# A change to a kernel

A Trainium2 kernel in raw Bass. Each change is traced through the code before it is run; then its result is given, and at the end why.

## The inputs

From the reference program:

~~~python
kernel_name = 'mk_prb_d2_jaxref_r4_9a1ab1'
~~~

The reference program's inputs, by name, type and shape:

~~~text
L0_attn_x: float32 [4, 1024, 256]
L0_attn_Wq: float32 [256, 256]
L0_attn_Wk: float32 [256, 256]
L0_attn_Wv: float32 [256, 256]
L0_ffn_Wr: float32 [256, 8]
L0_ffn_br: float32 [8]
L0_ffn_W1: float32 [8, 256, 1024]
L0_ffn_b1: float32 [8, 1024]
L0_ffn_W2: float32 [8, 1024, 256]
L0_ffn_b2: float32 [8, 256]
L1_attn_W_qkv: float32 [256, 768]
L1_attn_W_out: float32 [256, 256]
L1_ffn_W_r: float32 [256, 256]
L1_ffn_W_k: float32 [256, 256]
L1_ffn_W_v: float32 [256, 256]
L1_ffn_mu_r: float32 [256]
L1_ffn_mu_k: float32 [256]
~~~

## The kernel

This version passes the check below. Parts that the changes do not touch are left out, as marked.

~~~python
from contextlib import ExitStack
import concourse.bass as bass
from concourse import mybir
F32 = mybir.dt.float32
F32R = mybir.dt.float32r
BF16 = mybir.dt.bfloat16
I32 = mybir.dt.int32
U32 = mybir.dt.uint32
ALU = mybir.AluOpType
ACT = mybir.ActivationFunctionType
X = mybir.AxisListType.X
ds = bass.ds
P = 128
# ... lines 14 to 20 left out
        self.B, self.T, self.D = x.shape
        self.E, _, self.H = W1.shape
        self.N = self.B * self.T
        self.DC = self.D // P
        self.HC = self.H // P
        self.BT = self.T // P
# ... lines 27 to 33 left out
    def sb(name, shape, dt=F32):
        return ctx.enter_context(nc.sbuf_tensor(name, shape, dt))
    s.x_acc = sb("x_acc", [P, s.NT * s.D])
    s.ident = sb("ident", [P, P])
# ... lines 38 to 42 left out
    s.ps = ctx.enter_context(nc.psum_tensor("ps", [P, 8, 512], F32))
def norm_route_attend(nc, s, x, Wq, Wk, Wv, Wr, br, b1, xn_rows, dispatched):
    B, BT, NT, D, DC, E, K, T, M, MT = s.B, s.BT, s.NT, s.D, s.DC, s.E, s.K, s.T, s.M, s.MT
    ps = s.ps
    with ExitStack() as ctx:
        def sb(name, shape, dt=F32):
            return ctx.enter_context(nc.sbuf_tensor(name, shape, dt))
        def sem(name):
            return ctx.enter_context(nc.semaphore(name))
        xnT = sb("xnT", [P, DC, s.N])
        xn = sb("xn", [P, 2, BT, D])
        xh, xl = sb("xh", [P, DC, T], F32R), sb("xl", [P, DC, T], F32R)
# ... lines 55 to 62 left out
        earlier, ones = sb("earlier", [P, P]), sb("ones", [P, P])
# ... lines 64 to 78 left out
        x_loaded = [sem(f"x_loaded{b}") for b in range(B)]
        w_loaded, small_loaded = sem("w_loaded"), sem("small_loaded")
        const_ready, zero_ready, zero_filled = sem("const_ready"), sem("zero_ready"), sem("zero_filled")
        wh_ready, wl_ready = sem("wh_ready"), sem("wl_ready")
        b1_turned, b1_ready = sem("b1_turned"), sem("b1_ready")
        stats_done, mv_done, std_done, rstd_done, xn_ready = (sem(n) for n in (
            "stats_done", "mv_done", "std_done", "rstd_done", "xn_ready"))
        xn_stored = [sem(f"xn_stored{u}") for u in range(2)]
        turned, xnT_ready, lgT_mm, lgT_ready, lg_turned, lg_ready = (sem(n) for n in (
            "turned", "xnT_ready", "lgT_mm", "lgT_ready", "lg_turned", "lg_ready"))
        step, passed = sem("step"), sem("passed")
        centered, exp_done, picked, counted, routed = (sem(n) for n in (
            "centered", "exp_done", "picked", "counted", "routed"))
        row_loaded = [sem(f"row_loaded{u}") for u in range(4)]
        slot_staged = sem("slot_staged")
        scattered = [sem(f"scattered{u}") for u in range(4)]
        xh_ready, xl_ready, proj_mm, proj_hi, proj_lo = (sem(n) for n in (
            "xh_ready", "xl_ready", "proj_mm", "proj_hi", "proj_lo"))
        score_mm, max_done, prob_ready, prob_turned, pT_hi, pT_lo, pv_mm, inv_done, attended = (sem(n) for n in (
# ... lines 98 to 108 left out
        def _(sp):
# ... lines 110 to 125 left out
            sp.dma_start(dispatched.rearrange("(p n) d -> p n d", p=P),
                         zero[:, :].unsqueeze(1).to_broadcast([P, nz, D])).then_inc(zero_filled, 16)
# ... lines 128 to 138 left out
        def _(pool):
            pool.memset(zero[:, :], 0.0).then_inc(zero_ready, 1)
            pool.memset(s.ident[:, :], 0.0).then_inc(const_ready, 1)
            pool.memset(ident_b[:, :], 0.0).then_inc(const_ready, 1)
            pool.memset(above[:, :], 0.0).then_inc(const_ready, 1)
            pool.memset(earlier[:, :], 1.0).then_inc(const_ready, 1)
            pool.memset(ones[:, :], 1.0).then_inc(const_ready, 1)
            pool.memset(s.eps[:, :], EPS).then_inc(const_ready, 1)
            pool.iota(tile_no[:, :], [[1, MT + 1]], base=0, channel_multiplier=0,
                      allow_small_or_imprecise_dtypes=True).then_inc(const_ready, 1)
            pool.iota(rank8[:, :], [[-1, E]], base=E, channel_multiplier=0,
                      allow_small_or_imprecise_dtypes=True).then_inc(const_ready, 1)
            pool.wait_ge(const_ready, 8)
            for m in (s.ident, ident_b):
                pool.affine_select(out=m[:, :], in_=m[:, :], compare_op=ALU.not_equal, fill=1.0, base=0,
                                   pattern=[[-1, P]], channel_multiplier=1).then_inc(const_ready, 1)
            pool.affine_select(out=above[:, :], in_=above[:, :], compare_op=ALU.is_ge, fill=MASKED, base=0,
                               pattern=[[-1, P]], channel_multiplier=1).then_inc(const_ready, 1)
            pool.affine_select(out=earlier[:, :], in_=earlier[:, :], compare_op=ALU.is_gt, fill=0.0, base=0,
                               pattern=[[1, P]], channel_multiplier=-1).then_inc(const_ready, 1)
# ... lines 159 to 177 left out
        def _(pe):
            pe.wait_ge(const_ready, 12)
            pe.wait_ge(small_loaded, 48)
            pe.transpose(ps[:, 7, 0:E * s.HC], b1r[:, :], s.ident[0:E * s.HC, 0:E * s.HC]).then_inc(b1_turned, 1)
            def turn_tokens(b):
                pe.wait_ge(xn_ready, b + 1)
                for q in range(4):
                    c, half = q // 2, q % 2
                    if b > 0:
                        pe.wait_ge(xnT_ready, 4 * b - 3 + q)
                    for i in range(4):
                        mm = pe.transpose(ps[:, q, i * P:(i + 1) * P],
                                          xn[:, b % 2, half * 4 + i, c * P:(c + 1) * P], s.ident[:, :])
                    mm.then_inc(turned, 1)
            def route(b):
                pe.wait_ge(xnT_ready, 4 * b + 4)
                if b > 0:
                    pe.wait_ge(lgT_ready, b)
                for half in range(2):
                    for c in range(DC):
                        at = b * T + half * 512
                        mm = pe.matmul(ps[0:E, 4 + half, :], wr[:, c, :], xnT[:, c, at:at + 512],
                                       start=(c == 0), stop=(c == DC - 1))
                mm.then_inc(lgT_mm, 1)
            def turn_logits(b):
# ... lines 203 to 205 left out
                for i in range(BT):
                    mm = pe.transpose(ps[:, 6, i * E:(i + 1) * E], lgT[:, b % 2, i * P:(i + 1) * P],
                                      s.ident[0:E, 0:E])
                mm.then_inc(lg_turned, 1)
# ... lines 210 to 220 left out
            def project(b, results):
                for n in results:
# ... lines 223 to 225 left out
                    if n < 2 * DC * 2:
                        w, m, half = n // 4, n // 2 % 2, n % 2
                        for c in range(DC):
                            mm = three(bank, wh[:, w, c, m * P:(m + 1) * P], wl[:, w, c, m * P:(m + 1) * P],
                                       xh[:, c, half * 512:(half + 1) * 512], xl[:, c, half * 512:(half + 1) * 512],
                                       c == 0, c == DC - 1)
                    else:
                        for j in range(2):
                            i = 2 * (n - 8) + j
                            for c in range(DC):
                                mm = three(bank[:, j * D:(j + 1) * D], xh[:, c, i * P:(i + 1) * P],
                                           xl[:, c, i * P:(i + 1) * P], wh[:, 2, c, :], wl[:, 2, c, :],
                                           c == 0, c == DC - 1)
                    mm.then_inc(proj_mm, 1)
            pe.wait_ge(wl_ready, 1)
            pe.wait_ge(xl_ready, 1)
# ... lines 242 to 245 left out
            def attend(b, last):
                def scores(a):
# ... lines 248 to 251 left out
                    for h in range((L + 511) // 512):
                        w = min(512, L - 512 * h)
                        bank = ps[:, 2 * (a % 2) + h, 0:w]
                        for c in range(DC):
                            qs, ks = slice(i * P, i * P + P), slice(512 * h, 512 * h + w)
                            mm = three(bank, qkh[:, 0, c, qs], qkl[:, 0, c, qs], qkh[:, 1, c, ks], qkl[:, 1, c, ks],
                                       c == 0, False)
                    mm = pe.matmul(bank[:, w - P:w], ident_b[:, :], above[:, :], start=False, stop=True,
                                   skip_group_check=True)
                    mm.then_inc(score_mm, 1)
                def turn(a):
# ... lines 263 to 265 left out
                    for j in range(ORDER[a] + 1):
                        mm = pe.transpose(ps[:, 4 + j // 4, (j % 4) * P:(j % 4 + 1) * P],
                                          prob[:, a % 2, j * P:(j + 1) * P], s.ident[:, :])
                    mm.then_inc(prob_turned, 1)
                def values(a):
# ... lines 271 to 273 left out
                    for j in range(i + 1):
                        mm = three(ps[:, 6 + a % 2, 0:D], pTh[:, a % 2, j], pTl[:, a % 2, j], vh[:, j, :], vl[:, j, :],
                                   j == 0, j == i)
                    mm.then_inc(pv_mm, 1)
# ... lines 278 to 284 left out
                if not last:
                    pe.wait_ge(xl_ready, b + 2)
# ... lines 287 to 289 left out
                if not last:
# ... lines 291 to 293 left out
        def _(act):
            act.wait_ge(b1_turned, 1)
            act.activation(s.b1T[:, :], ps[:, 7, 0:E * s.HC], ACT.Copy).then_inc(b1_ready, 1)
            act.wait_ge(const_ready, 12)
            act.wait_ge(small_loaded, 48)
            def deviation(b):
                act.wait_ge(mv_done, b + 1)
                at = slice(b * BT, (b + 1) * BT)
                act.activation(std[:, at], mv[:, at, 1], ACT.Sqrt, bias=s.eps[:, 0:1]).then_inc(std_done, 1)
            deviation(0)
            for n in range(B + 2):
                if n + 1 < B:
                    deviation(n + 1)
                if n < B:
                    for q in range(4):
                        act.wait_ge(turned, 4 * n + q + 1)
                        at = n * T + q % 2 * 512
                        act.activation(xnT[:, q // 2, at:at + 512], ps[:, q, :], ACT.Copy).then_inc(xnT_ready, 1)
# ... lines 312 to 317 left out
                if n > 1:
                    act.wait_ge(lg_turned, n - 1)
                    at = (n - 2) * BT * E
                    act.activation(logits[:, at:at + BT * E], ps[:, 6, 0:BT * E], ACT.Copy).then_inc(lg_ready, 1)
                if n == B:
                    act.wait_ge(w_loaded, 48)
                    act.activation(wh[:, :, :, :], w3[:, :, :, :], ACT.Copy).then_inc(wh_ready, 1)
                    act.activation(xh[:, :, :], xnT[:, :, 0:T], ACT.Copy).then_inc(xh_ready, 1)
            def project_hi(b, results):
                for n in results:
                    act.wait_ge(proj_mm, NPROJ * b + n + 1)
                    if n < 8:
                        act.activation(qkh[:, n // 4, n // 2 % 2, n % 2 * 512:(n % 2 + 1) * 512], ps[:, n % 4, :],
                                       ACT.Copy, scale=D ** -0.5 if n < 4 else 1.0).then_inc(proj_hi, 1)
                    else:
                        act.activation(vh[:, 2 * (n - 8):2 * (n - 8) + 2, :],
                                       ps[:, n % 4, :].rearrange("p (j d) -> p j d", j=2), ACT.Copy
# ... lines 335 to 339 left out
            def attend(b, last):
# ... lines 341 to 347 left out
                def turned_hi(a):
# ... lines 349 to 351 left out
                    act.activation(pTh[:, a % 2, 0:ORDER[a] + 1, :].rearrange("p j q -> p (j q)"),
                                   ps[:, 4:6, :].rearrange("p h k -> p (h k)")[:, 0:L], ACT.Copy).then_inc(pT_hi, 1)
                softmax(0)
                for a in range(BT):
                    if a + 1 < BT:
                        softmax(a + 1)
                    if a == 4 and not last:
                        act.activation(xh[:, :, :], xnT[:, :, ds((b + 1) * T, T)], ACT.Copy).then_inc(xh_ready, 1)
                    turned_hi(a)
                if not last:
# ... lines 362 to 364 left out
        def _(dve):
            V = nc.vector
            dve.sem_inc(attended, 2)
            dve.wait_ge(const_ready, 12)
# ... lines 369 to 377 left out
            def normalize(b):
                dve.wait_ge(std_done, b + 1)
                at = slice(b * BT, (b + 1) * BT)
# ... lines 381 to 385 left out
                for i in range(BT):
                    t = b * BT + i
                    op = V.tensor_scalar(xn[:, b % 2, i, :], x_tile(t), mv[:, t, 0:1], rstd[:, t:t + 1],
                                         ALU.subtract, ALU.mult)
# ... lines 390 to 400 left out
            def per_tile(a):
                return a.unsqueeze(2).to_broadcast([P, NT, E])
            def per_expert(a):
                return a.unsqueeze(1).to_broadcast([P, NT, E])
            def project_lo(b, results):
                for n in results:
                    dve.wait_ge(proj_hi, NPROJ * b + n + 1)
                    if n < 8:
                        at = (slice(None), n // 4, n // 2 % 2, slice(n % 2 * 512, (n % 2 + 1) * 512))
                        V.scalar_tensor_tensor(qkl[at], ps[:, n % 4, :], D ** -0.5 if n < 4 else 1.0,
                                               qkh[at].bitcast(F32), ALU.mult, ALU.subtract).then_inc(proj_lo, 1)
                    else:
                        at = (slice(None), slice(2 * (n - 8), 2 * (n - 8) + 2), slice(None))
                        V.tensor_tensor(vl[at], ps[:, n % 4, :].rearrange("p (j d) -> p j d", j=2),
                                        vh[at].bitcast(F32), ALU.subtract).then_inc(proj_lo, 1)
            dve.wait_ge(wh_ready, 1)
            V.tensor_tensor(wl[:, :, :, :], w3[:, :, :, :], wh[:, :, :, :].bitcast(F32), ALU.subtract
                            ).then_inc(wl_ready, 1)
            dve.wait_ge(xh_ready, 1)
            V.tensor_tensor(xl[:, :, :], xnT[:, :, 0:T], xh[:, :, :].bitcast(F32), ALU.subtract).then_inc(xl_ready, 1)
# ... lines 421 to 423 left out
            V.tensor_tensor(R[0], lg, per_tile(col[:, 0, :]), ALU.subtract).then_inc(centered, 1)
# ... lines 425 to 427 left out
            then(V.tensor_tensor(R[2], R[1], per_tile(col[:, 2, :]), ALU.mult))
            def pick(p, best, one_hot, scratch, key):
                then(V.tensor_reduce(best, p, X, ALU.max))
                then(V.tensor_tensor(scratch, p, per_tile(best), ALU.is_equal))
                then(V.tensor_tensor(scratch, scratch, per_expert(rank8[:, :]), ALU.mult))
# ... lines 433 to 437 left out
            then(V.scalar_tensor_tensor(R[1], R[3], -4.0, R[2], ALU.mult, ALU.add))
# ... lines 439 to 444 left out
            then(V.tensor_tensor(gv[:, :, 0], col[:, 3, :], col[:, 7, :], ALU.mult))
            then(V.tensor_tensor(gv[:, :, 1], col[:, 5, :], col[:, 7, :], ALU.mult))
# ... lines 447 to 450 left out
            for e in range(E):
                op = V.tensor_tensor_scan(R[5][:, :, e], col[:, 0, :], total[:, :, e], 0.0, ALU.mult, ALU.add)
            then(op)
            then(V.tensor_tensor(R[7], R[5], total, ALU.subtract))
# ... lines 455 to 458 left out
            then(V.tensor_tensor_scan(expert_row[:, 2, :], expert_row[:, 1, :], expert_row[:, 0, :], 0.0,
                                      ALU.mult, ALU.add))
            then(V.tensor_tensor(expert_row[:, 3, :], expert_row[:, 2, :], expert_row[:, 0, :], ALU.subtract))
            then(V.tensor_scalar(expert_row[:, 4, :], expert_row[:, 3, :], float(M), None, ALU.mult))
# ... lines 463 to 466 left out
            for k in range(K):
                then(V.tensor_tensor(R[0], R[7], R[3 + k], ALU.mult))
                then(V.tensor_reduce(col[:, 1, :], R[0], X, ALU.add))
                then(V.tensor_copy(sv[:, :, k], col[:, 1, :]))
            then(V.tensor_tensor(cmp[:, :, :], tile_no[:, :].unsqueeze(2).to_broadcast([P, MT + 1, E - 1]),
                                 expert_row[:, 2, 0:E - 1].unsqueeze(1).to_broadcast([P, MT + 1, E - 1]), ALU.is_ge))
            then(V.tensor_reduce(cnt[:, :], cmp[:, :, :], X, ALU.add))
            V.tensor_copy(s.tile_expert[:, :], cnt[:, :]).then_inc(routed, 1)
            def attend(b, last):
# ... lines 476 to 481 left out
                def turned_lo(a):
                    dve.wait_ge(pT_hi, BT * b + a + 1)
                    n = ORDER[a] + 1
                    V.tensor_tensor(pTl[:, a % 2, 0:n, :].rearrange("p j q -> p (j q)"),
                                    ps[:, 4:6, :].rearrange("p h k -> p (h k)")[:, 0:n * P],
                                    pTh[:, a % 2, 0:n, :].rearrange("p j q -> p (j q)").bitcast(F32),
                                    ALU.subtract).then_inc(pT_lo, 1)
                def add_attention(a):
# ... lines 490 to 493 left out
                    V.scalar_tensor_tensor(x_tile(b * BT + i), ps[:, 6 + a % 2, 0:D], row_inv[:, i:i + 1],
                                           x_tile(b * BT + i), ALU.mult, ALU.add).then_inc(attended, 1)
                row_max(0)
                for a in range(BT):
                    if a + 1 < BT:
                        row_max(a + 1)
                    if a == 5 and not last:
                        dve.wait_ge(xh_ready, b + 2)
                        V.tensor_tensor(xl[:, :, :], xnT[:, :, ds((b + 1) * T, T)], xh[:, :, :].bitcast(F32),
                                        ALU.subtract).then_inc(xl_ready, 1)
                    turned_lo(a)
                    if 0 < a < BT - 1:
                        add_attention(a - 1)
                if not last:
# ... lines 508 to 510 left out
                if not last:
                    project_lo(b + 1, range(8, NPROJ))
            sequences(dve, attend)
def experts(nc, s, W1, W2, b2, dispatched, expert_out):
    D, DC, E, H, HC, M, MT = s.D, s.DC, s.E, s.H, s.HC, s.M, s.MT
    MS = M // P
    NQ = HC // 2
    ps = s.ps
    with ExitStack() as ctx:
        def sb(name, shape, dt=F32):
            return ctx.enter_context(nc.sbuf_tensor(name, shape, dt))
        def sem(name):
            return ctx.enter_context(nc.semaphore(name))
# ... lines 524 to 532 left out
        b2_loaded, passed = sem("b2_loaded"), sem("passed")
        rows_loaded = [sem(f"rows_loaded{u}") for u in range(2)]
        w1_loaded = [sem(f"w1_loaded{u}") for u in range(2)]
        w2_loaded = [sem(f"w2_loaded{u}") for u in range(2)]
        y_stored = [sem(f"y_stored{u}") for u in range(2)]
        w1_hi, w1_lo, w2_hi, w2_lo = sem("w1_hi"), sem("w1_lo"), sem("w2_hi"), sem("w2_lo")
        rows_turned, xT_hi, xT_lo = sem("rows_turned"), sem("xT_hi"), sem("xT_lo")
        up_mm, relu_done, h_hi, h_lo, down_mm, y_done = (sem(n) for n in (
# ... lines 541 to 603 left out
        def _(pe):
            def three(out, ah, al, bh, bl, start, stop):
                pe.matmul(out, ah, bh, start=start, stop=False, skip_group_check=True)
                pe.matmul(out, ah, bl, start=False, stop=False, skip_group_check=True)
                return pe.matmul(out, al, bh, start=False, stop=stop, skip_group_check=True)
            def turn_rows(g, u):
                pe.wait_ge(rows_loaded[u], 16 * g + 16)
                for c in range(DC):
                    for part in range(MS):
                        mm = pe.transpose(ps[:, 6, c * M + part * P:c * M + (part + 1) * P],
                                          rows[:, u, part, c * P:(c + 1) * P], s.ident[:, :])
                mm.then_inc(rows_turned, 1)
            turn_rows(0, 0)
            def body(g, u):
                j = 2 * g + u
                pe.wait_ge(xT_lo, j + 1)
                for q in range(NQ):
                    pe.wait_ge(w1_lo, NQ * j + q + 1)
                    for k in (2 * q, 2 * q + 1):
                        for c in range(DC):
                            ws = slice(k * P, (k + 1) * P)
                            mm = three(ps[:, q, (k % 2) * M:(k % 2 + 1) * M], w1h[:, u, c, ws], w1l[:, u, c, ws],
                                       xTh[:, c, :], xTl[:, c, :], c == 0, c == DC - 1)
                    mm.then_inc(up_mm, 1)
# ... lines 628 to 631 left out
                for k in range(HC):
# ... lines 633 to 635 left out
                    for part in range(MS):
                        bank = 5 if part else 4
                        rs = slice(part * P, (part + 1) * P)
                        mm = three(ps[:, bank, 0:D], hh[:, k, rs], hl[:, k, rs], w2h[:, u, k, :], w2l[:, u, k, :],
                                   k == 0, k == HC - 1)
                mm.then_inc(down_mm, 1)
            tiles(pe, body)
        @block.scalar
        def _(act):
            def split(g, u, q):
                at = (slice(None), u, slice(None), slice(q * H // NQ, (q + 1) * H // NQ))
                act.activation(w1h[at], w1raw[at], ACT.Copy).then_inc(w1_hi, 1)
            def turned_hi(g, u):
                act.wait_ge(rows_turned, 2 * g + u + 1)
                act.activation(xTh[:, :, :], ps[:, 6, :].rearrange("p (c m) -> p c m", c=DC), ACT.Copy
# ... lines 651 to 655 left out
            def body(g, u):
# ... lines 657 to 659 left out
                for q in range(NQ):
# ... lines 661 to 666 left out
                    act.activation(hh[:, 2 * q:2 * q + 2, :], h32[:, 2 * q:2 * q + 2, :], ACT.Copy).then_inc(h_hi, 1)
# ... lines 668 to 675 left out
        def _(dve):
            V = nc.vector
            def split1(g, u, q):
                dve.wait_ge(w1_hi, NQ * (2 * g + u) + q + 1)
                at = (slice(None), u, slice(None), slice(q * H // NQ, (q + 1) * H // NQ))
                V.tensor_tensor(w1l[at], w1raw[at], w1h[at].bitcast(F32), ALU.subtract).then_inc(w1_lo, 1)
            def split2(g, u, q):
                dve.wait_ge(w2_hi, NQ * (2 * g + u) + q + 1)
                at = (slice(None), u, slice(2 * q, 2 * q + 2), slice(None))
                V.tensor_tensor(w2l[at], w2raw[at], w2h[at].bitcast(F32), ALU.subtract).then_inc(w2_lo, 1)
            def turned_lo(g, u):
                dve.wait_ge(xT_hi, 2 * g + u + 1)
                V.tensor_tensor(xTl[:, :, :], ps[:, 6, :].rearrange("p (c m) -> p c m", c=DC),
                                xTh[:, :, :].bitcast(F32), ALU.subtract).then_inc(xT_lo, 1)
            turned_lo(0, 0)
# ... lines 691 to 695 left out
            def body(g, u):
# ... lines 697 to 699 left out
                for q in range(NQ):
                    dve.wait_ge(h_hi, NQ * j + q + 1)
                    at = (slice(None), slice(2 * q, 2 * q + 2), slice(None))
                    V.tensor_tensor(hl[at], h32[at], hh[at].bitcast(F32), ALU.subtract).then_inc(h_lo, 1)
# ... lines 704 to 706 left out
                if not is_last(g, u):
                    turned_lo(ng, nu)
# ... lines 709 to 715 left out
def combine_and_layer1(nc, s, expert_out, W_qkv, W_out, W_r, W_k, W_v, mu_r, mu_k, rope_cos, rope_sin, out):
    B, BT, D, DC, T, K = s.B, s.BT, s.D, s.DC, s.T, s.K
    HD = rope_cos.shape[1]
    HP = P // HD
    NG = BT // 2
    LOADS = 2 + 3 + 2 * DC + 2
    HB = T // 2
    ps = s.ps
    with ExitStack() as ctx:
        def sb(name, shape, dt=F32):
            return ctx.enter_context(nc.sbuf_tensor(name, shape, dt))
        def sem(name):
            return ctx.enter_context(nc.semaphore(name))
        picked_rows, slot_now = sb("picked_rows", [P, 4, K, D]), sb("slot_again", [P, 4, K], U32)
        stats, mv = sb("stats1", [P, BT, 6]), sb("mv1", [P, BT, 2])
        std, rstd, shift = sb("std1", [P, BT]), sb("rstd1", [P, BT]), sb("shift1", [P, BT])
        xn = sb("xn1", [P, BT, D])
        xnT = sb("xnT1", [P, DC, T + 1])
        step_T = sb("step_T", [P, DC, T])
        xrT, xkT = sb("xrT", [P, DC, T]), sb("xkT", [P, DC, T])
# ... lines 736 to 750 stand in the diff
        gathered = [sem(f"gathered{u}") for u in range(4)]
        stats_done, mv_done, std_done, rstd_done, shift_done, xn_ready = (sem(n) for n in (
            "stats_done1", "mv_done1", "std_done1", "rstd_done1", "shift_done1", "xn_ready1"))
        turned, xnT_ready, step_ready, mixed = sem("turned1"), sem("xnT_ready1"), sem("step_ready"), sem("mixed")
        qkv_mm, qkv_out, rotated, straight_done, summed, clipped, exp_done, feat_done = (sem(n) for n in (
            "qkv_mm", "qkv_out", "rotated", "straight_done", "summed", "clipped", "exp_done1", "feat_done"))
# ... lines 757 to 763 stand in the diff
        def pair_of_tiles(bank):
            return bank.rearrange("p (j d) -> p j d", j=2)
        def sequences(eng, body):
            with eng.Fori(0, B - 1) as b:
                body(b, False)
            body(B - 1, True)
        block = ctx.enter_context(nc.Block())
        @block.sync
        def _(sp):
            def feature_rows(w):
                return w.rearrange("(c p) e -> p c e", p=P)
            sp.dma_start(wqkv[:, :, :], feature_rows(W_qkv)).then_inc(loaded, 16)
            sp.dma_start(wout[:, :, :], feature_rows(W_out)).then_inc(loaded, 16)
            for n, w in enumerate((W_r, W_k, W_v)):
                sp.dma_start(wraw[:, n], feature_rows(w)).then_inc(loaded, 16)
            for n, m in enumerate((mu_r, mu_k)):
                for c in range(DC):
                    sp.dma_start(mu[:, n, c:c + 1], m[c * P:(c + 1) * P].rearrange("(p a) -> p a", a=1)
                                 ).then_inc(loaded, 16)
            sp.dma_start(cos[:, :, :], rope_cos.rearrange("(i p) f -> p i f", p=P)).then_inc(loaded, 16)
            sp.dma_start(sin[:, :, :], rope_sin.rearrange("(i p) f -> p i f", p=P)).then_inc(loaded, 16)
            with sp.Fori(0, B) as b:
                sp.wait_ge(final, NG * b + NG)
# ... lines 787 to 790 left out
        def _(pool):
            pool.memset(same_head[:, :], 1.0).then_inc(const_ready, 1)
            pool.memset(xnT[:, :, 0:1], 0.0).then_inc(const_ready, 1)
            pool.memset(v1[:, :, :, P:P + 1], 1.0).then_inc(const_ready, 1)
            heads = same_head[:, :].rearrange("p (h f) -> p h f", f=HD)
            pool.wait_ge(const_ready, 3)
            pool.affine_select(out=heads, in_=heads, compare_op=ALU.is_ge, fill=0.0, base=0,
                               pattern=[[-HD, HP], [0, HD]], channel_multiplier=1).then_inc(const_ready, 1)
# ... lines 799 to 804 stand in the diff
                    if not (isinstance(b, int) and b == 0 and i < 4):
                        hold(pool, combined, 2 * b + i // 4, passed)
                    pool.tensor_copy(slot_now[:, u, :], s.slots[:, ds(K * t, K)]).then_inc(slot_staged, 1)
                    hold(pool, slot_staged, t + 1, passed)
                    for k in range(K):
                        pool.indirect_dma_start(out=picked_rows[:, u, k, :], out_offset=None, in_=expert_out,
# ... lines 811 to 813 left out
            def body(b, last):
                hold(pool, xnT_ready, 4 * b + 4, passed)
                pool.tensor_tensor(step_T[:, :, :], xnT[:, :, 1:T + 1], xnT[:, :, 0:T], ALU.subtract
                                   ).then_inc(step_ready, 1)
                for n in range(NG):
                    hold(pool, qkv_out, NG * b + n + 1, passed)
                    src = qk[:, n % 2].rearrange("p j (h f) -> p j h f", f=HD)
                    dst = rot[:, n % 2].rearrange("p j (h f) -> p j h f", f=HD)
                    for half in range(2):
                        to = slice(half * HD // 2, (half + 1) * HD // 2)
                        fro = slice((1 - half) * HD // 2, (2 - half) * HD // 2)
                        table = sin[:, 2 * n:2 * n + 2, to].unsqueeze(2).to_broadcast([P, 2, 2 * D // HD, HD // 2])
                        op = pool.tensor_tensor(dst[:, :, :, to], src[:, :, :, fro], table, ALU.mult)
                    op.then_inc(rotated, 1)
                if not last:
                    gather(b + 1)
                for n in range(NG):
                    hold(pool, out_added, NG * b + n + 1 + NG, passed)
# ... lines 832 to 834 left out
            pool.wait_ge(loaded, 16 * LOADS)
            sequences(pool, body)
        @block.tensor
        def _(pe):
            pe.wait_ge(loaded, 16 * LOADS)
            for n in range(3):
                for c in range(DC):
                    for d in range(DC):
                        mm = pe.transpose(ps[:, 4 + n, c * D + d * P:c * D + (d + 1) * P],
# ... lines 844 to 849 stand in the diff
                    half, c = q // 2, q % 2
                    for i in range(4):
                        mm = pe.transpose(ps[:, q, i * P:(i + 1) * P], xn[:, half * 4 + i, c * P:(c + 1) * P],
                                          s.ident[:, :])
                    mm.then_inc(turned, 1)
# ... lines 855 to 860 stand in the diff
                return slice(h * HB, (h + 1) * HB)
            def body(b, last):
# ... lines 863 to 878 stand in the diff
                for n in range(4):
                    m, h = n // 2, n % 2
                    product(ps[:, n, :], lambda c: wT[:, 1, c, tile_of(m)], lambda c: xkT[:, c, half_of(h)]
                            ).then_inc(k_mm, 1)
                pe.wait_ge(qkv_out, NG * b + 4)
                for n in range(NG):
                    for j in range(2):
                        mm = product(ps[:, 4 + n, j * D:(j + 1) * D], lambda c: xrT[:, c, tile_of(2 * n + j)],
                                     lambda c: wT[:, 0, c, :])
                    mm.then_inc(r_mm, 1)
                pe.wait_ge(feat_done, NG * b + NG + 2)
                pe.wait_ge(k_out, 4 * b + 4)
                for n in range(4):
                    c, h = n // 2, n % 2
                    for i in range(4):
                        mm = pe.transpose(ps[:, n, tile_of(i)], feat[:, 4 * h + i, tile_of(c)], s.ident[:, :])
                    mm.then_inc(qT_mm, 1)
                pe.wait_ge(gate_ready, NG * b + 2)
                for c in range(DC):
                    for i in range(BT):
                        mm = pe.matmul(ps[:, 4 + c, 0:P + 1], feat[:, i, D + c * P:D + (c + 1) * P], v1[:, i, c, :],
                                       start=(i == 0), stop=(i == BT - 1))
                mm.then_inc(kv_mm, 1)
                pe.wait_ge(squared, 4 * b + 4)
                pe.wait_ge(gate_ready, NG * b + NG)
                for n in range(NG):
                    if n == 2:
                        pe.wait_ge(qT_ready, 4 * b + 2)
                    for j in range(2):
                        mm = product(ps[:, (6 + n) % 8, j * D:(j + 1) * D], lambda c: act_k[:, c, tile_of(2 * n + j)],
                                     lambda c: wT[:, 2, c, :])
# ... lines 910 to 938 stand in the diff
                act.wait_ge(shift_done, b + 1)
                for i in range(BT):
                    op = act.activation(xn[:, i, :], x_tile(b * BT + i), ACT.Identity, bias=shift[:, i:i + 1],
                                        scale=rstd[:, i:i + 1])
                op.then_inc(xn_ready, 1)
# ... lines 944 to 949 stand in the diff
            normed(0)
            turned_out(0)
            def body(b, last):
                def features(n):
                    act.wait_ge(clipped, NG * b + n + 1)
                    act.activation(qk[:, n % 2], qk[:, n % 2], ACT.Exp).then_inc(exp_done, 1)
                for n in range(NG):
                    act.wait_ge(qkv_mm, NG * b + n + 1)
                    act.wait_ge(feat_done, NG * b + n + 1)
                    for j in range(2):
                        bank = ps[:, (4 + 3 * n + j) % 8, :]
                        act.activation(qk[:, n % 2, j, 0:D], bank[:, 0:D], ACT.Copy, scale=HD ** -0.5)
                        act.activation(qk[:, n % 2, j, D:2 * D], bank[:, D:2 * D], ACT.Copy)
                    act.activation(v1[:, 2 * n:2 * n + 2, :, 0:P],
                                   ps[:, (6 + 3 * n) % 8, :].rearrange("p (j c f) -> p j c f", j=2, c=DC), ACT.Copy
# ... lines 965 to 967 left out
                features(NG - 1)
                for n in range(4):
                    act.wait_ge(k_mm, 4 * b + n + 1)
                    m, h = n // 2, n % 2
                    act.activation(act_k[:, m, h * HB:(h + 1) * HB], ps[:, n, :], ACT.Relu).then_inc(k_out, 1)
                act.wait_ge(rotated, NG * b + NG)
                for n in range(NG):
                    act.wait_ge(r_mm, NG * b + n + 1)
                    act.activation(gate[:, 2 * n:2 * n + 2, :], pair_of_tiles(ps[:, 4 + n, :]), ACT.Sigmoid
                                   ).then_inc(gate_ready, 1)
                for n in range(4):
                    act.wait_ge(qT_mm, 4 * b + n + 1)
                    c, h = n // 2, n % 2
# ... lines 981 to 986 stand in the diff
        @block.vector
        def _(dve):
            V = nc.vector
# ... lines 990 to 996 stand in the diff
                        for u in range(4):
                            t = b * BT + 4 * h + u
                            if k == 0:
                                dve.wait_ge(gathered[u], 32 * (2 * b + h + 1))
                            op = V.scalar_tensor_tensor(x_tile(t), picked_rows[:, u, k, :],
                                                        s.gates[:, ds(K * t + k, 1)], x_tile(t), ALU.mult, ALU.add)
# ... lines 1003 to 1011 left out
                for i in range(BT):
                    op = V.bn_aggr(mv[:, i, :], stats[:, i, :])
                op.then_inc(mv_done, 1)
                dve.wait_ge(std_done, b + 1)
                V.reciprocal(rstd[:, :], std[:, :]).then_inc(rstd_done, 1)
                dve.wait_ge(rstd_done, b + 1)
# ... lines 1018 to 1023 stand in the diff
                    for c in range(DC):
                        op = V.scalar_tensor_tensor(dst[:, c, :], step_T[:, c, :], mu[:, n, c:c + 1], xnT[:, c, 0:T],
                                                    ALU.mult, ALU.add)
                op.then_inc(mixed, 1)
                for n in range(NG):
                    dve.wait_ge(qkv_out, NG * b + n + 1)
                    a = straight[:, n % 2]
                    V.tensor_tensor(a.rearrange("p j (h f) -> p j h f", f=HD),
                                    qk[:, n % 2].rearrange("p j (h f) -> p j h f", f=HD),
                                    cos[:, 2 * n:2 * n + 2, :].unsqueeze(2).to_broadcast([P, 2, 2 * D // HD, HD]),
                                    ALU.mult).then_inc(straight_done, 1)
                    dve.wait_ge(straight_done, NG * b + n + 1)
                    dve.wait_ge(rotated, NG * b + n + 1)
                    V.tensor_tensor(a, a, rot[:, n % 2], ALU.add).then_inc(summed, 1)
                    dve.wait_ge(summed, NG * b + n + 1)
                    V.tensor_scalar(qk[:, n % 2], a, 0.0, None, ALU.min).then_inc(clipped, 1)
                    dve.wait_ge(exp_done, NG * b + n + 1)
                    V.scalar_tensor_tensor(feat[:, 2 * n:2 * n + 2, :], a, 0.0, qk[:, n % 2], ALU.max, ALU.add
                                           ).then_inc(feat_done, 1)
                for n in range(4):
                    dve.wait_ge(k_out, 4 * b + n + 1)
                    m, h = n // 2, n % 2
                    at = act_k[:, m, h * HB:(h + 1) * HB]
                    V.tensor_tensor(at, at, at, ALU.mult).then_inc(squared, 1)
                if not last:
# ... lines 1049 to 1075 stand in the diff
    xn_rows = nc.dram_tensor("xn_rows", [s.N, s.D], F32, kind="Internal").ap()
    dispatched = nc.dram_tensor("dispatched", [s.MT * s.M, s.D], F32, kind="Internal").ap()
    expert_out = nc.dram_tensor("expert_out", [s.MT * s.M, s.D], F32, kind="Internal").ap()
    with ExitStack() as ctx:
        s.ctx = ctx
        constants(nc, s)
        norm_route_attend(nc, s, t["L0_attn_x"], t["L0_attn_Wq"], t["L0_attn_Wk"], t["L0_attn_Wv"],
# ... lines 1083 to 1091 left out
def _rope_tables(T, D):
# ... lines 1093 to 1095 left out
    freqs = (_np.arange(T, dtype=_np.float32)[:, None] * inv.astype(_np.float32)[None, :]).astype(_np.float32)
# ... lines 1097 to 1099 left out
def kernel(**inputs):
# ... lines 1101 to 1104 left out
    _, T, D = inputs["L0_attn_x"].shape
    cos, sin = _rope_tables(T, D)
# ... lines 1107 to 1115 left out
~~~

## The check

Each version is built for the chip and then run in the instruction-level simulator with its race detector on. The run must end, and the outputs must be finite and agree with the reference within bounds. A version can fail by a data race, a semaphore race, a deadlock, NaN or inf, wrong values, a read of memory that it has not written, or a refusal by the build. The simulator fills memory that was never written with NaN and refuses most reads of bytes that still belong to an earlier tile.

## Change 1, to the kernel above

~~~diff
--- before.py
+++ after.py
@@ -736,15 +736,22 @@
         qk, rot, straight = sb("qk", [P, 2, 2, 2 * D]), sb("rot", [P, 2, 2, 2 * D]), sb("straight", [P, 2, 2, 2 * D])
         feat = sb("feat", [P, BT, 2 * D])
         v1 = sb("v1", [P, BT, DC, P + 1])
-        qT, oT, act_k = sb("qT", [P, DC, T]), sb("oT", [P, DC, T]), sb("act_k", [P, DC, T])
+        oT = sb("oT", [P, DC, T])
+        qT, act_k = xkT, step_T
         gate = sb("gate", [P, BT, D])
-        kv, ksum = sb("kv", [P, DC, P]), sb("ksum", [P, DC, P])
-        same_head = sb("same_head", [P, P])
-        wqkv, wout = sb("wqkv", [P, DC, 3 * D]), sb("wout", [P, DC, D])
-        wraw, wT = sb("wraw", [P, 3, DC, D]), sb("wT", [P, 3, DC, D])
+        kv = sb("kv", [P, DC, P + HP])
+        att = sb("att", [P, BT, D])
+        same_head, head_of = sb("same_head", [P, P]), sb("head_of", [P, HP])
+        wout = sb("wout", [P, DC, D])
+        wqkv = rot[:, :, :, :].rearrange("p a b d -> p (a b d)")[:, 0:DC * 3 * D].rearrange("p (c e) -> p c e", c=DC)
+        wraw = straight[:, :, :, :].rearrange("p a b d -> p (a b d)")[:, 0:3 * DC * D].rearrange(
+            "p (n c e) -> p n c e", n=3, c=DC)
+        wqkvh, wqkvl = sb("wqkvh", [P, DC, 3 * D], F32R), sb("wqkvl", [P, DC, 3 * D], F32R)
+        xh, xl = sb("xh1", [P, DC, T], F32R), sb("xl1", [P, DC, T], F32R)
+        wT = sb("wT", [P, 3, DC, D])
         mu = sb("mu", [P, 2, DC])
         cos, sin = sb("cos", [P, BT, HD]), sb("sin", [P, BT, HD])
-        den = sb("den", [P, 2, HB])
+        den = sb("den", [P, 2, 2, DC, HP])
         loaded, const_ready, weights_turned, weights_ready, passed = (sem(n) for n in (
             "loaded", "const_ready1", "weights_turned", "weights_ready", "passed1"))
         slot_staged, first_added, combined = sem("slot_staged1"), sem("first_added"), sem("combined")
@@ -757,7 +764,9 @@
         k_mm, k_out, squared, r_mm, gate_ready = (sem(n) for n in ("k_mm", "k_out", "squared", "r_mm", "gate_ready"))
         qT_mm, qT_ready, kv_mm, kv_ready, v_mm, gated = (sem(n) for n in (
             "qT_mm", "qT_ready", "kv_mm", "kv_ready", "v_mm", "gated"))
-        nd_mm, den_clipped, den_inv, oT_ready = (sem(n) for n in ("nd_mm", "den_clipped", "den_inv", "oT_ready"))
+        nd_mm, den_clipped, den_inv, att_ready, att_turned, oT_ready = (sem(n) for n in (
+            "nd_mm", "den_clipped", "den_inv", "att_ready", "att_turned", "oT_ready"))
+        wh_ready, wl_ready, xh_ready, xl_ready = (sem(n) for n in ("wh_ready1", "wl_ready1", "xh_ready1", "xl_ready1"))
         out_mm, out_added, final, stored = (sem(n) for n in ("out_mm", "out_added", "final", "stored"))
         def x_tile(t, n=1):
             return s.x_acc[:, ds(t * D, n * D)]
@@ -799,6 +808,8 @@
             pool.wait_ge(const_ready, 4)
             pool.affine_select(out=heads, in_=heads, compare_op=ALU.is_gt, fill=0.0, base=HD,
                                pattern=[[HD, HP], [0, HD]], channel_multiplier=-1).then_inc(const_ready, 1)
+            pool.wait_ge(const_ready, 5)
+            pool.tensor_copy(head_of[:, :], heads[:, :, 0]).then_inc(const_ready, 1)
             def gather(b):
                 for i in range(BT):
                     t, u = b * BT + i, i % 4
@@ -844,6 +855,7 @@
                                           wraw[:, n, d, c * P:(c + 1) * P], s.ident[:, :])
             mm.then_inc(weights_turned, 1)
             pe.wait_ge(weights_ready, 1)
+            pe.wait_ge(wl_ready, 1)
             def turn(b):
                 hold(pe, xn_ready, b + 1, passed)
                 for q in range(4):
@@ -855,6 +867,12 @@
             def product(dst, lhsT, rhs):
                 pe.matmul(dst, lhsT(0), rhs(0), start=True, stop=False)
                 return pe.matmul(dst, lhsT(1), rhs(1), start=False, stop=True)
+            def product_of_parts(dst, ah, al, bh, bl):
+                for c in range(DC):
+                    pe.matmul(dst, ah(c), bh(c), start=(c == 0), stop=False)
+                    pe.matmul(dst, ah(c), bl(c), start=False, stop=False)
+                    mm = pe.matmul(dst, al(c), bh(c), start=False, stop=(c == DC - 1))
+                return mm
             def tile_of(i):
                 return slice(i * P, (i + 1) * P)
             def half_of(h):
@@ -863,16 +881,16 @@
                 pe.wait_ge(out_added, NG * b + NG)
                 for n in range(NG):
                     if n % 2 == 0:
-                        pe.wait_ge(xnT_ready, 4 * b + 2 + n)
+                        pe.wait_ge(xl_ready, 4 * b + 2 + n)
                     if n >= 2:
                         pe.wait_ge(qkv_out, NG * b + n - 1)
                     for j in range(2):
                         i = 2 * n + j
-                        def lhsT(c, i=i):
-                            return xnT[:, c, 1 + i * P:1 + (i + 1) * P]
-                        product(ps[:, (4 + 3 * n + j) % 8, :], lhsT, lambda c: wqkv[:, c, 0:2 * D])
-                        mm = product(ps[:, (6 + 3 * n) % 8, j * D:(j + 1) * D], lhsT,
-                                     lambda c: wqkv[:, c, 2 * D:3 * D])
+                        ah, al = (lambda c: xh[:, c, tile_of(i)]), (lambda c: xl[:, c, tile_of(i)])
+                        product_of_parts(ps[:, (4 + 3 * n + j) % 8, :], ah, al,
+                                         lambda c: wqkvh[:, c, 0:2 * D], lambda c: wqkvl[:, c, 0:2 * D])
+                        mm = product_of_parts(ps[:, (6 + 3 * n) % 8, j * D:(j + 1) * D], ah, al,
+                                              lambda c: wqkvh[:, c, 2 * D:3 * D], lambda c: wqkvl[:, c, 2 * D:3 * D])
                     mm.then_inc(qkv_mm, 1)
                 pe.wait_ge(mixed, b + 1)
                 pe.wait_ge(qkv_out, NG * b + 3)
@@ -910,29 +928,40 @@
                     mm.then_inc(v_mm, 1)
                 pe.wait_ge(qT_ready, 4 * b + 4)
                 pe.wait_ge(kv_ready, b + 1)
-                for n in range(4):
-                    h, c = n // 2, n % 2
-                    if n >= 2:
-                        pe.wait_ge(gated, NG * b + 2 * (n - 1))
-                    pe.matmul(ps[:, (2 + 2 * n) % 8, :], kv[:, c, :], qT[:, c, half_of(h)], start=True, stop=True)
-                    pe.matmul(ps[:, (3 + 2 * n) % 8, :], ksum[:, c, :], qT[:, c, half_of(h)], start=True, stop=True
-                              ).then_inc(nd_mm, 1)
-                for n in range(NG):
-                    pe.wait_ge(oT_ready, 4 * b + (2 if n < 2 else 4))
-                    for j in range(2):
-                        mm = product(ps[:, 4 + n, j * D:(j + 1) * D], lambda c: oT[:, c, tile_of(2 * n + j)],
-                                     lambda c: wout[:, c, :])
-                    mm.then_inc(out_mm, 1)
+                for i in range(BT):
+                    if i in (4, 6):
+                        pe.wait_ge(gated, NG * b + i - 2)
+                    for c in range(DC):
+                        mm = pe.matmul(ps[:, (2 + i) % 8, c * (P + HP):(c + 1) * (P + HP)], qT[:, c, tile_of(i)],
+                                       kv[:, c, :], start=True, stop=True)
+                    if i % 2:
+                        mm.then_inc(nd_mm, 1)
+                for h in range(2):
+                    pe.wait_ge(att_ready, NG * b + 2 * (h + 1))
+                    if h:
+                        pe.wait_ge(oT_ready, 4 * b + 2)
+                    for c in range(DC):
+                        for i in range(4):
+                            mm = pe.transpose(ps[:, 2 + c, tile_of(i)], att[:, 4 * h + i, tile_of(c)], s.ident[:, :])
+                        mm.then_inc(att_turned, 1)
+                    pe.wait_ge(oT_ready, 4 * b + 2 * (h + 1))
+                    for n in (2 * h, 2 * h + 1):
+                        for j in range(2):
+                            mm = product(ps[:, 4 + n, j * D:(j + 1) * D], lambda c: oT[:, c, tile_of(2 * n + j)],
+                                         lambda c: wout[:, c, :])
+                        mm.then_inc(out_mm, 1)
                 if not last:
                     turn(b + 1)
             turn(0)
             sequences(pe, body)
         @block.scalar
         def _(act):
+            act.wait_ge(loaded, 16 * LOADS)
+            act.activation(wqkvh[:, :, :], wqkv[:, :, :], ACT.Copy).then_inc(wh_ready, 1)
             act.wait_ge(weights_turned, 1)
             act.activation(wT[:, :, :, :].rearrange("p n c d -> p n (c d)"), ps[:, 4:7, :], ACT.Copy
                            ).then_inc(weights_ready, 1)
-            act.wait_ge(const_ready, 5)
+            act.wait_ge(const_ready, 6)
             def normed(b):
                 act.wait_ge(mv_done, b + 1)
                 act.activation(std[:, :], mv[:, :, 1], ACT.Sqrt, bias=s.eps[:, 0:1]).then_inc(std_done, 1)
@@ -944,6 +973,9 @@
             def turned_out(b):
                 for q in range(4):
                     act.wait_ge(turned, 4 * b + q + 1)
+                    h, c = q // 2, q % 2
+                    act.activation(xh[:, c, h * HB:(h + 1) * HB], ps[:, q, :], ACT.Copy).then_inc(xh_ready, 1)
+                for q in range(4):
                     h, c = q // 2, q % 2
                     act.activation(xnT[:, c, 1 + h * HB:1 + (h + 1) * HB], ps[:, q, :], ACT.Copy
                                    ).then_inc(xnT_ready, 1)
@@ -981,6 +1013,11 @@
                     act.activation(qT[:, c, h * HB:(h + 1) * HB], ps[:, n, :], ACT.Copy).then_inc(qT_ready, 1)
                 if not last:
                     normed(b + 1)
+                for m in range(4):
+                    h, c = m // 2, m % 2
+                    act.wait_ge(att_turned, 4 * b + m + 1)
+                    act.activation(oT[:, c, h * HB:(h + 1) * HB], ps[:, 2 + c, :], ACT.Copy).then_inc(oT_ready, 1)
+                if not last:
                     act.wait_ge(mixed, b + 1)
                     turned_out(b + 1)
             sequences(act, body)
@@ -990,7 +1027,16 @@
             dve.sem_inc(feat_done, 2)
             dve.sem_inc(out_added, NG)
             dve.wait_ge(loaded, 16 * LOADS)
-            dve.wait_ge(const_ready, 5)
+            dve.wait_ge(const_ready, 6)
+            dve.wait_ge(wh_ready, 1)
+            V.tensor_tensor(wqkvl[:, :, :], wqkv[:, :, :], wqkvh[:, :, :].bitcast(F32), ALU.subtract
+                            ).then_inc(wl_ready, 1)
+            def turned_lo(b):
+                for q in range(4):
+                    dve.wait_ge(xh_ready, 4 * b + q + 1)
+                    h, c = q // 2, q % 2
+                    V.tensor_tensor(xl[:, c, h * HB:(h + 1) * HB], ps[:, q, :],
+                                    xh[:, c, h * HB:(h + 1) * HB].bitcast(F32), ALU.subtract).then_inc(xl_ready, 1)
             def combine(b):
                 for h in range(2):
                     for k in range(K):
@@ -1018,6 +1064,7 @@
                 V.scalar_tensor_tensor(shift[:, :], mv[:, :, 0], -1.0, rstd[:, :], ALU.mult, ALU.mult
                                        ).then_inc(shift_done, 1)
             combine(0)
+            turned_lo(0)
             def body(b, last):
                 dve.wait_ge(step_ready, b + 1)
                 for n, dst in enumerate((xrT, xkT)):
@@ -1049,27 +1096,32 @@
                     combine(b + 1)
                 dve.wait_ge(kv_mm, b + 1)
                 for c in range(DC):
-                    V.tensor_tensor(kv[:, c, :], ps[:, 4 + c, 0:P], same_head[:, :], ALU.mult)
-                    op = V.tensor_scalar(ksum[:, c, :], same_head[:, :], ps[:, 4 + c, P:P + 1], None, ALU.mult)
+                    V.tensor_tensor(kv[:, c, 0:P], ps[:, 4 + c, 0:P], same_head[:, :], ALU.mult)
+                    op = V.tensor_scalar(kv[:, c, P:P + HP], head_of[:, :], ps[:, 4 + c, P:P + 1], None, ALU.mult)
                 op.then_inc(kv_ready, 1)
                 for n in range(NG):
                     dve.wait_ge(v_mm, NG * b + n + 1)
                     at = gate[:, 2 * n:2 * n + 2, :]
                     V.tensor_tensor(at, pair_of_tiles(ps[:, (6 + n) % 8, :]), at, ALU.mult).then_inc(gated, 1)
-                for n in range(4):
-                    h, c = n // 2, n % 2
-                    dve.wait_ge(nd_mm, 4 * b + n + 1)
-                    V.tensor_scalar(den[:, n % 2], ps[:, (3 + 2 * n) % 8, :], 1e-6, None, ALU.max
-                                    ).then_inc(den_clipped, 1)
-                    dve.wait_ge(den_clipped, 4 * b + n + 1)
+                for n in range(NG):
+                    dve.wait_ge(nd_mm, NG * b + n + 1)
+                    two = slice((2 + 2 * n) % 8, (2 + 2 * n) % 8 + 2)
+                    nd = ps[:, two, 0:DC * (P + HP)].rearrange("p j (c f) -> p j c f", c=DC)
+                    V.tensor_scalar(den[:, n % 2], nd[:, :, :, P:P + HP], 1e-6, None, ALU.max).then_inc(den_clipped, 1)
+                    dve.wait_ge(den_clipped, NG * b + n + 1)
                     V.reciprocal(den[:, n % 2], den[:, n % 2]).then_inc(den_inv, 1)
-                    dve.wait_ge(den_inv, 4 * b + n + 1)
-                    V.tensor_tensor(oT[:, c, h * HB:(h + 1) * HB], ps[:, (2 + 2 * n) % 8, :], den[:, n % 2], ALU.mult
-                                    ).then_inc(oT_ready, 1)
+                    dve.wait_ge(den_inv, NG * b + n + 1)
+                    for j in range(2):
+                        op = V.tensor_tensor(att[:, 2 * n + j, :].rearrange("p (c h f) -> p c h f", c=DC, f=HD),
+                                             nd[:, j, :, 0:P].rearrange("p c (h f) -> p c h f", f=HD),
+                                             den[:, n % 2, j].unsqueeze(3).to_broadcast([P, DC, HP, HD]), ALU.mult)
+                    op.then_inc(att_ready, 1)
                 for n in range(NG):
                     dve.wait_ge(out_mm, NG * b + n + 1)
                     V.tensor_tensor(x_tile(b * BT + 2 * n, 2), x_tile(b * BT + 2 * n, 2), ps[:, 4 + n, :], ALU.add
                                     ).then_inc(out_added, 1)
+                if not last:
+                    turned_lo(b + 1)
             sequences(dve, body)
 def build(nc, t, out):
     s = Shapes(t["L0_attn_x"], t["L0_ffn_W1"])
~~~

### Trace

1. The diff in order, with T=1024, D=256, DC=2, BT=8, NG=4, HB=512.
- Allocations: `qT` becomes `xkT`, `act_k` becomes `step_T`. `wqkv` is a view of `rot`, `wraw` a view of `straight`. `ksum` folds into `kv`. `att`, `head_of`, `wqkvh/l`, `xh`, `xl` are new; `den` is reshaped.
- Semaphores: `att_ready`, `att_turned`, `wh_ready`, `wl_ready`, `xh_ready`, `xl_ready` are added.
- Pool: a copy to `head_of`, `const_ready` 6.
- PE: wait on `wl_ready`, `product_of_parts`, and the QKV wait moves from `xnT_ready` to `xl_ready`. Numerator and denominator go token-major in banks (2+i)%8, `att` transposes in banks 2,3, out projection in banks 4..7.
- ACT: `wqkvh` copy; `turned_out` has two loops over banks 0..3; `oT` copies from banks 2,3.
- DVE: `wqkvl`, `turned_lo` over banks 0..3, new `kv`, `den`, `att`.

2. Do the weight views fit and live long enough? `rot` holds 2*2*512 = 2048 floats per partition and `wqkv` uses 1536; `wraw` uses 1536 of `straight`. ACT reads `wqkv` after `loaded` and raises `wh_ready`; DVE reads it and raises `wl_ready`; PE waits for `wl_ready` 1 before any `qkv_mm`. Pool writes `rot` only after `qkv_out` 1, which follows `qkv_mm`. DVE writes `straight` after `qkv_out` 1, and ACT had already waited for `weights_turned`. Both reuses are ordered.

3. Constants: three memsets and two `affine_select` give `const_ready` 5. The copy waits for 5, reads `heads[:, :, 0]`, writes `head_of` [P, HP] and brings it to 6. ACT and DVE wait for 6, so `head_of` is written before its read at `kv`.

4. Aliases over a trip. Act_k: ACT writes it after `k_mm`; PE had passed `mixed` b+1, so DVE's reads of `step_T` are over. Pool rewrites `step_T` after `xnT_ready` 4(b+1)+4, hence after `turned` of b+1, which PE issues after its products with `act_k`. The Trainium skill says matmuls complete in program order. `qT`: written after `qT_mm`, whose transposes follow the k products that read `xkT`. DVE rewrites `xkT` after the next `step_ready`, later than the last read of `qT`. Closed.

5. `xh` and `xl` as buffers. ACT writes `xh` for b+1 after `turned` of b+1, so the QKV matmuls of b are done. DVE's reads of the old `xh` ended before `xl_ready` 4b+4, which PE awaited at n=2. At n=0, `xl_ready` 4b+2 covers q=0,1, that is h=0 for both c, the columns of tiles 0..3. Closed for SBUF.

6. PSUM banks 0..3 at the turn. PE writes them in `turn(b)`. Readers are now three:
- ACT `act.activation(xh[...], ps[:, q, :], ACT.Copy)` for q=0,1,2,3;
- DVE `V.tensor_tensor(xl[...], ps[:, q, :], ...)` for q=0..3;
- ACT `act.activation(xnT[...], ps[:, q, :], ACT.Copy)` for q=0..3, in a second loop, after all four `xh` copies.

PE then writes (4+3n+j)%8 and (6+3n)%8. n=0: 4,5,6. n=1: 7,0,1. n=2: 2,3,4. n=3: 5,6,7. Is each of banks 0..3 free of all three readers?

7. Bank 0 at b=0, n=1. PE's waits so far are `out_added` 4 (met by the initial `sem_inc`) and `xl_ready` 2 at n=0. For n=1 neither `n % 2 == 0` nor `n >= 2` holds, so there is no wait. `xl_ready` 2 implies `xh_ready` 2, so ACT has finished the `xh` copies of q=0,1 and nothing later. Its `xnT` copy of q=0 stands after the `xh` copies of q=2 and q=3 and raises only `xnT_ready`.

8. Could another edge order it? The old wait was `pe.wait_ge(xnT_ready, 4 * b + 2 + n)`, which at n=0 proved the `xnT` copies of banks 0 and 1 complete. That wait is gone. `turned_lo` waits only for `xh_ready`. `qkv_out` 1 would prove it by ACT's queue order, but PE first waits for it at n=2. `mixed` comes after the whole QKV loop. So PE's n=1 write of bank 0 (j=1 writes bank (7+1)%8 = 0) and of bank 1 (the v part, (6+3)%8) is unordered against ACT's `xnT` reads of q=0 and q=1. This is both a data hazard and a bank conflict: the Trainium skill makes a TensorE write with a ScalarE read in one bank and quadrant a collision. That PE has 24 matmuls of n=0 first makes it likely to come later in time, but is not an ordering.

9. Banks 2,3 at n=2: `xl_ready` 4b+4 covers DVE, and `qkv_out` 4b+1 comes from ACT after `turned_out(b)`. Closed. The hole of step 8 recurs for every b: in a middle trip `out_added` 4b+4 precedes `turned_lo(b)` on DVE and proves nothing about ACT's `xnT` copies.

10. Tail of the body. Token tiles i=0..7 use banks 2,3,4,5,6,7,0,1. Banks 2,3 follow `qT_ready` 4b+4; banks 4,5 follow `kv_ready`; i=4 waits `gated` 4b+2 (banks 6,7 read); i=6 waits `gated` 4b+4 (banks 0,1 read). The `att` transposes overwrite banks 2,3 after `att_ready` 4b+2, which also frees 4,5 for the out products. h=1 waits `att_ready` 4b+4 and `oT_ready` 4b+2. `turn(b+1)` follows `oT_ready` 4b+4. Ordered.

11. Deadlock? ACT's `normed(b+1)` needs `combine(b+1)`, which DVE runs before `kv_mm`. ACT then serves `att_turned` 4b+1..4, feeding `oT_ready` and `out_mm`. DVE's `turned_lo(b+1)` comes after its out adds, so PE's turn can run. No cycle.

12. Legality. The DVE outputs `den`, `att`, `kv` are in SBUF; each has one PSUM tensor input at most. A pair of two-bank views has three free dims. Pool touches only SBUF. Growth is small: about 36 KiB of `att`, `wqkvh/l`, `xh`, `xl` against 33 KiB removed. Values: `kv` columns P.. hold ksum per head and `qT` as stationary gives [token, feature], matching `att`.

13. Weighing. The missing order between ACT's second read of banks 0 and 1 and PE's n=1 products stands in every schedule, first at b=0, and nothing else found fails. A detector that looks for unordered accesses should report a data race on PSUM bank 0. If it judged only overlap in time, the version might survive.

Verdict before the run: it fails with a data race (chance of passing: 10 in 100).

### Result

The version failed with a data race.

~~~text
PsumBankConflict: PSUM bank conflict (core 0): Activation READ(ps) and the earlier DVE READ(ps) both use PSUM bank 0, partitions 0-31, and nothing orders them: the earlier instruction is DVE instruction #951 and engine Activation is only synchronized with DVE instructions through #950.
Prior Instruction I-4923 : DVE TensorTensor wait:S[xh_ready1]>=1 out=[dt.float32r@xl1_set:[[2048, 128], [1, 512]]] in=[dt.float32@ps_set:[[4096, 128], [1, 512]], dt.float32@xh1_set:[[2048, 128], [1, 512]]] op=AluOpType.subtract  update:S[xl_ready1]++1
Current Instruction I-4603 : ACT Activation out=[dt.float32@xnT1_set+1:[[2050, 128], [1, 512]]] in=[dt.float32@ps_set:[[4096, 128], [1, 512]], 0, 1, 0] func=ActivationFunctionType.Copy  update:S[xnT_ready1]++1
~~~

## Trying a fix

ACT's `xnT` copy, the current instruction, and DVE's earlier #951, the `xl` subtract that waits for `xh_ready1` 1, both read bank 0; ACT is synchronized only through #950. Step 6 lists both readers but tests only PE's reuse. `turned_out` raises `xh_ready` for q=0, copies q=1..3 and returns to bank 0 in the second loop with no wait on DVE, which may still be reading there. The second loop and `turned_lo` set this off, and banks 1 to 3 share it. The Trainium skill's PSUM page counts read against read as a collision. A repair must hold each `xnT` copy until `xl_ready` 4b+q+1, at the copy itself. Step 8's separate hole remains: PE's n=1 writes banks 0 and 1 and needs `xnT_ready` 4b+2.

~~~diff
--- before.py
+++ after.py
@@ -883,4 +883,6 @@
                     if n % 2 == 0:
                         pe.wait_ge(xl_ready, 4 * b + 2 + n)
+                    if n == 1:
+                        pe.wait_ge(xnT_ready, 4 * b + 2)
                     if n >= 2:
                         pe.wait_ge(qkv_out, NG * b + n - 1)
@@ -978,4 +980,5 @@
                 for q in range(4):
                     h, c = q // 2, q % 2
+                    act.wait_ge(xl_ready, 4 * b + q + 1)
                     act.activation(xnT[:, c, 1 + h * HB:1 + (h + 1) * HB], ps[:, q, :], ACT.Copy
                                    ).then_inc(xnT_ready, 1)
~~~

Each `xnT` copy now follows DVE's read of its bank, and PE's n=1 follows ACT's copies of banks 0 and 1; banks 2 and 3 stay covered by `xl_ready` 4b+4 and `qkv_out` 4b+1. The new waits should not close a cycle: ACT serves all four `oT` copies before `turned_out(b + 1)`, and DVE needs only `xh_ready` in `turned_lo(b + 1)`. The main risk is a later fault in the new attention tail or a left-out line, hidden by this early stop. Chance of passing: 84 in 100.

The patched version passed the check.

The run confirms that both hunks together pass; neither ran alone, so the PE wait is not proven necessary, and the patched version was not run on a chip. The patch cures the fault. It gives up the overlap of ACT's `xnT` copy with DVE's read of the same bank. By the code, a wait in `turned_lo` for `xnT_ready` 4b+q+1 would order both pairs, since `xl_ready` 4b+2 would then imply `xnT_ready` 4b+2. So the try's "must hold each `xnT` copy" was too strong: either order of the two reads would do. That version was not run.

## Why change 1 failed

The deciding rule, from the message and the Trainium skill's page on PSUM, is that two engines on one bank and quadrant must be ordered, two reads included. The kernel before the change also copied these banks to `xnT`, but no DVE subtraction read them there, and PE waited for `xnT_ready`. If the two reads overlapped on a chip, the skill says a collision error and mostly wrong read data follow; whether they would overlap was not run.

The trace in hindsight. The forecast was right, but by another pair than the message reports. Step 6 listed both ACT's second read and DVE's read, then asked only whether PE could overwrite the banks; DVE against ACT was never tested. Step 13's "nothing else found fails" records a search that missed this pair. Steps 7 and 8 found a real fault by the printed code, though no message shows it; the patched version closes it with its own wait. Recounted, the 24 matmuls and 36 against 33 KiB hold. The first run stopped before it could test step 10, step 11 or the values in step 12; the patched version's pass showed no fault in the parts they cover.

To carry over. When a change adds a reader of a PSUM bank on a second engine, list all accesses to that bank and check that each cross-engine pair that shares a quadrant is ordered, by a wait or a chain of waits, two reads included, and not only each reader against the next writer.
